# A change to a kernel

A Trainium2 kernel in raw Bass. Each change is traced through the code before it is run; then its result is given, and at the end why.

## The inputs

From the reference program:

~~~python
kernel_name = 'mk_seq_postln_d1_jaxref_r8_a45d28'
_drawn_inputs = setup_inputs
def setup_inputs(seed: int=0):
    np.random.seed(seed)
    _w = jnp.asarray
    def _L0_attn_setup():
        import jax, jax.numpy as jnp
        import numpy as np
        HEADS = 16
        DIM_HEAD = 64
        EPS = 1e-08
        key = jax.random.key(seed)
        ks = jax.random.split(key, 5)
        B, N, D = (2, 256, 128)
        inner = HEADS * DIM_HEAD
        return {'x': jax.random.normal(ks[0], (B, N, D), jnp.float32), 'Wq': jax.random.normal(ks[1], (D, inner), jnp.float32) * D ** (-0.5), 'Wkv': jax.random.normal(ks[2], (D, 2 * inner), jnp.float32) * D ** (-0.5), 'Wo': jax.random.normal(ks[3], (inner, D), jnp.float32) * inner ** (-0.5), 'bo': jax.random.normal(ks[4], (D,), jnp.float32) * 0.02}
    _L0_attn_in = _L0_attn_setup()
    def _L0_ffn_setup():
        import jax, jax.numpy as jnp
        import numpy as np
        DIM = 128
        def _reference_tuple_inner(x, W_r, W_k, W_v, mu_r, mu_k):
            B, T, C = x.shape
            x_prev = jnp.concatenate([jnp.zeros((B, 1, C), x.dtype), x[:, :-1, :]], axis=1)
            xr = mu_r * x + (1.0 - mu_r) * x_prev
            xk = mu_k * x + (1.0 - mu_k) * x_prev
            r = jax.nn.sigmoid(jnp.einsum('btc,dc->btd', xr, W_r))
            k = jnp.einsum('btc,dc->btd', xk, W_k)
            k_act = jnp.square(jax.nn.relu(k))
            out = r * jnp.einsum('btc,dc->btd', k_act, W_v)
            new_state = x[:, -1, :]
            return (out, new_state)
        key = jax.random.key(seed)
        ks = jax.random.split(key, 6)
        B, T, C = (8, 256, DIM)
        x = jax.random.normal(ks[0], (B, T, C), dtype=jnp.float32)
        s = 1.0 / np.sqrt(C)
        W_r = jax.random.uniform(ks[1], (C, C), jnp.float32, -s, s)
        W_k = jax.random.uniform(ks[2], (C, C), jnp.float32, -s, s)
        W_v = jax.random.uniform(ks[3], (C, C), jnp.float32, -s, s)
        mu_r = jax.random.uniform(ks[4], (C,), jnp.float32)
        mu_k = jax.random.uniform(ks[5], (C,), jnp.float32)
        return {'x': x, 'W_r': W_r, 'W_k': W_k, 'W_v': W_v, 'mu_r': mu_r, 'mu_k': mu_k}
    _L0_ffn_in = _L0_ffn_setup()
    _d = {'L0_attn_x': _L0_attn_in['x'], 'L0_attn_Wq': _L0_attn_in['Wq'], 'L0_attn_Wkv': _L0_attn_in['Wkv'], 'L0_attn_Wo': _L0_attn_in['Wo'], 'L0_attn_bo': _L0_attn_in['bo'], 'L0_ffn_W_r': _L0_ffn_in['W_r'], 'L0_ffn_W_k': _L0_ffn_in['W_k'], 'L0_ffn_W_v': _L0_ffn_in['W_v'], 'L0_ffn_mu_r': _L0_ffn_in['mu_r'], 'L0_ffn_mu_k': _L0_ffn_in['mu_k']}
    _x0 = _d['L0_attn_x']
    _d['L0_attn_x'] = jax.random.normal(jax.random.fold_in(jax.random.key(seed), 1), (4, 1024, 128), dtype=_x0.dtype)
    del _x0
    return _d
def setup_inputs(seed=0):
    import zlib
    import numpy as np
    out = dict(_drawn_inputs(seed))
    spreads = {}
    factors = {'L0_attn_bo': 2.765, 'L0_ffn_W_r': 3.168, 'L0_ffn_mu_r': 6.253}
    for name, (base, spread) in spreads.items():
        noise = np.random.default_rng([zlib.crc32(name.encode()), seed]).standard_normal(out[name].shape)
        drawn = base * np.exp(spread * noise) if base else spread * noise
        out[name] = jnp.asarray(drawn.astype(out[name].dtype))
    for name, factor in factors.items():
        out[name] = (out[name] * factor).astype(out[name].dtype)
    return out
~~~

## The kernel

This version passes the check below.

~~~python
from contextlib import ExitStack
import concourse.bass as bass
from concourse import mybir
F32 = mybir.dt.float32
F32R = mybir.dt.float32r
ALU = mybir.AluOpType
ACT = mybir.ActivationFunctionType
P = 128
B, N, C = 4, 1024, 128
HEADS, DH = 16, 64
TILES = N // P
PAIRS = HEADS // 2
ALL_PAIRS = B * PAIRS
SLOTS = 2 * TILES
HALF = N // 2
SCALE = DH ** -0.5
EPS_SUM = 1e-8
EPS_LN = 1e-5
RING = 6
XSLOTS = 3
MASKED = 3.0e38
FIRST_BLOCKS = [t + 1 if t < 4 else (t + 1) // 2 for t in range(TILES)]
QUADS = [(t, j, m) for t, h in enumerate(FIRST_BLOCKS) for j, m in ((0, h), (h, t + 1 - h)) if m]
NQ = len(QUADS)
FIRST_QUAD = [next(n for n, q in enumerate(QUADS) if q[0] == t) for t in range(TILES)] + [NQ]
QK = [("q", 0), ("q", 1), ("k", 0), ("k", 1)]
QK0 = [("q", 0), ("k", 0), ("k", 1), ("q", 1)]
QK_AT = {0: 0, 1: 1, 3: 2, 5: 3}
V_AT = 1
X_AT = 1
OUT_AT = {3: 0, 7: 1}
NORM_AT = {2: 0, 6: 1}
TURN_AT = {0: ((1, 7),), 1: ((0, 0),), 3: ((0, 1), (0, 2)), 5: ((0, 3), (0, 4)), 7: ((0, 5), (0, 6))}
PV_BEFORE = {2: (0, 1, 2), 4: (3, 4, 5, 6, 7)}
PV_OWN = {6: (0, 1, 2, 3)}
SUMS_AT = 1
MIX_AT = 4
def turned_in(p, t):
    return [(p - back, u) for back, u in TURN_AT.get(t, ()) if 0 <= p - back < ALL_PAIRS]
def x_half(p):
    b, r = p // PAIRS + 1, p % PAIRS
    return [(b, r - 1)] if b < B and r in (1, 2) else []
def slot_of(p, t, a):
    return 2 * ((TILES * p + t) % (RING // 2)) + a
NSHARED = 4
UNITS = []
for _p in range(ALL_PAIRS + 1):
    for _t in range(TILES):
        _first = [("qk", _p + 1, 0, QK_AT[_t])] if _t in QK_AT and _p + 1 < ALL_PAIRS else []
        _quads = [[("quad", q, a, n) for q, u in turned_in(_p, _t) for n in range(FIRST_QUAD[u], FIRST_QUAD[u + 1])]
                  for a in range(2)]
        if _t == 0:
            UNITS += _first + _quads[0] + _quads[1]
            continue
        UNITS += _quads[0] + _first
        if _t == V_AT and _p < ALL_PAIRS:
            UNITS += [("v", _p // 2, 0, 2 * (_p % 2) + n) for n in range(2)]
        if _t == X_AT and _p < ALL_PAIRS:
            UNITS += [("x", b, 0, c) for b, c in x_half(_p)]
        if _t in OUT_AT and _p > 0:
            UNITS.append(("out", _p - 1, 0, OUT_AT[_t]))
        UNITS += _quads[1]
        if _t == 2 and _p > 0:
            UNITS.append(("pv", _p - 1, 0, 1))
        if _t == 4 and _p > 0:
            UNITS.append(("pv done", _p - 1, 0, 1))
        if _t == 6 and _p < ALL_PAIRS:
            UNITS.append(("pv", _p, 0, 0))
            UNITS.append(("pv done", _p, 0, 0))
BANK, BANK_BEFORE, _last, _turn = {}, {}, {}, list(range(NSHARED))
for _unit in UNITS:
    if _unit[0] == "pv done":
        _turn.append(BANK[("pv",) + _unit[1:]])
        continue
    BANK[_unit] = _turn.pop(0)
    if BANK[_unit] in _last:
        BANK_BEFORE[_unit] = _last[BANK[_unit]]
    _last[BANK[_unit]] = _unit
    if _unit[0] != "pv":
        _turn.append(BANK[_unit])
def norms_before(b, half):
    return max(2 * b - 1, 0) if half == 0 else min(2 * b + 2, 2 * B - 1)
def at_least(eng, sem, value):
    if value <= 0:
        return
    eng.wait_ge(sem, value)
def build(nc, x, wq, wkv, wo, bo, w_r, w_k, w_v, mu_r, mu_k, out):
    r_dram = nc.dram_tensor("recips", [2, 2, N], F32).ap()
    with ExitStack() as ctx:
        def sb(name, shape, dt=F32):
            return ctx.enter_context(nc.sbuf_tensor(name, shape, dt))
        def psum(name, shape):
            return ctx.enter_context(nc.psum_tensor(name, shape, F32))
        def sem(name):
            return ctx.enter_context(nc.semaphore(name))
        ident = sb("ident", [P, P])
        xs = sb("xs", [P, XSLOTS, 2, N], F32R)
        ws = sb("ws", [P, 3, 2, N], F32R)
        wos = sb("wos", [P, PAIRS, C])
        qs = sb("qs", [P, 2, 2, N], F32R)
        ks = sb("ks", [P, 2, 2, N], F32R)
        vs = sb("vs", [P, 2, TILES, 2, P])
        tile = sb("tile", [P, RING, N])
        neg_max = sb("neg_max", [P, RING])
        sums = sb("sums", [P, 2, 2, TILES])
        sums_eps = sb("sums_eps", [P, 2, 2, TILES])
        recips = sb("recips_sb", [P, 2, 2, TILES])
        pt0 = sb("pt0", [P, 2, 4, HALF])
        pt1 = sb("pt1", [P, 2, 8, HALF])
        ot = sb("ot", [P, N])
        rb = sb("rb", [P, N])
        y = sb("y", [P, B * N])
        x1t = sb("x1t", [P, 1 + N])
        full = [x1t[:, 1:1 + HALF], x1t[:, 1 + HALF:1 + N]]
        bo_col = sb("bo_col", [P, 1])
        small = sb("small", [P, 4])
        eps_col = sb("eps_col", [P, 1])
        ffn_t = sb("ffn_t", [P, 3, C])
        stats = sb("stats", [P, TILES, 6])
        mv = [sb(f"mv{n}", [P, TILES, 2]) for n in range(2)]
        dev = [sb(f"dev{n}", [P, TILES]) for n in range(2)]
        rstd = [sb(f"rstd{n}", [P, TILES]) for n in range(2)]
        ps_s = [psum("ps_s0", [P, N]), psum("ps_s1", [P, N])]
        ps_x = [psum(f"ps_x{n}", [P, HALF]) for n in range(NSHARED)]
        ps_t = [bank[:, :].rearrange("p (b i) -> p b i", b=4) for bank in ps_x]
        idle = pt1[:, :, :, :].rearrange("p a j n -> p (a j n)")
        x_raw = [idle[:, 0:N]] + [y[:, b * N:(b + 1) * N] for b in range(1, B)]
        w_raw = [idle[:, (B + n) * N:(B + n + 1) * N] for n in range(3)]
        w_ffn = idle[:, 7 * N:7 * N + 3 * C].rearrange("p (w c) -> p w c", w=3)
        s_ident = sem("s_ident")
        s_x0raw = [sem(f"s_x0raw{c}") for c in range(2)]
        s_xraw = [sem(f"s_xraw{b}") for b in range(B)]
        s_w0raw = [sem(f"s_w0raw{w}") for w in range(3)]
        s_wraw = sem("s_wraw")
        s_bo = sem("s_bo")
        s_small = sem("s_small")
        s_wo = sem("s_wo")
        s_xturned = sem("s_xturned")
        s_xhi = sem("s_xhi")
        s_xlo = sem("s_xlo")
        s_xy = sem("s_xy")
        s_w0hi = sem("s_w0hi")
        s_w0lo = sem("s_w0lo")
        s_whi = sem("s_whi")
        s_wlo = sem("s_wlo")
        s_proj0 = sem("s_proj0")
        s_hi0 = sem("s_hi0")
        s_lo0 = sem("s_lo0")
        s_proj = sem("s_proj")
        s_full = sem("s_full")
        s_qkhi = sem("s_qkhi")
        s_qklo = sem("s_qklo")
        s_vproj = sem("s_vproj")
        s_vs = sem("s_vs")
        s_scores = sem("s_scores")
        s_evac = sem("s_evac")
        s_masked = sem("s_masked")
        s_exp = sem("s_exp")
        s_turned = [sem("s_turned0"), sem("s_turned1")]
        s_pt = [sem("s_pt0"), sem("s_pt1")]
        s_pv = sem("s_pv")
        s_ot = sem("s_ot")
        s_eps = sem("s_eps")
        s_recip = sem("s_recip")
        s_rdram = sem("s_rdram")
        s_rb = sem("s_rb")
        s_norm = sem("s_norm")
        s_out = sem("s_out")
        s_yadd = sem("s_yadd")
        f_mu = sem("f_mu")
        f_yt = sem("f_yt")
        f_stats = sem("f_stats")
        f_mv = sem("f_mv")
        f_dev = sem("f_dev")
        f_rstd = sem("f_rstd")
        f_x1 = sem("f_x1")
        f_x1t = sem("f_x1t")
        f_x1c = sem("f_x1c")
        f_prev = sem("f_prev")
        f_mix = sem("f_mix")
        f_k = sem("f_k")
        f_relu = sem("f_relu")
        f_act = sem("f_act")
        f_r = sem("f_r")
        f_sig = sem("f_sig")
        f_v = sem("f_v")
        f_gate = sem("f_gate")
        f_sum = sem("f_sum")
        f_fin = sem("f_fin")
        f_w = sem("f_w")
        f_wt = sem("f_wt")
        f_wc = sem("f_wc")
        f_stored = sem("f_stored")
        def tokens(cols):
            return cols.rearrange("p (t c) -> p t c", t=TILES)
        x1 = [tokens(tile[:, n, :]) for n in (0, 1)]
        gate = [tokens(tile[:, n, :]) for n in (2, 3)]
        flat0 = pt0[:, :, :, :].rearrange("p a j n -> p (a j n)")
        mix_r = [flat0[:, n * N:(n + 1) * N] for n in (0, 1)]
        mix_k = [flat0[:, n * N:(n + 1) * N] for n in (2, 3)]
        relu = [idle[:, n * N:(n + 1) * N] for n in (0, 1)]
        fin = [tokens(y[:, b * N:(b + 1) * N]) for b in range(B)]
        block = ctx.enter_context(nc.Block())
        @block.sync
        def _(sp):
            def load_tokens(b, done):
                sp.dma_start(x_raw[b].rearrange("p (t c) -> p t c", t=TILES),
                             x[b, :, :].rearrange("(t p) c -> p t c", p=P)).then_inc(done, 16)
            for c in range(2):
                sp.dma_start(x_raw[0][:, c * HALF:(c + 1) * HALF].rearrange("p (t c) -> p t c", t=4),
                             x[0, c * HALF:(c + 1) * HALF, :].rearrange("(t p) c -> p t c", p=P)
                             ).then_inc(s_x0raw[c], 16)
            sp.dma_start(w_raw[0][:, 2 * P:N], wq[:, 2 * P:N]).then_inc(s_wraw, 16)
            sp.dma_start(w_raw[1][:, 2 * P:N], wkv[:, 2 * P:N]).then_inc(s_wraw, 16)
            sp.dma_start(w_raw[2][:, 2 * P:N], wkv[:, N + 2 * P:2 * N]).then_inc(s_wraw, 16)
            for n, w in enumerate((w_r, w_k, w_v)):
                sp.dma_start(w_ffn[:, n, :], w).then_inc(f_w, 16)
            for b in range(1, B):
                load_tokens(b, s_xraw[b])
            sp.dma_start(wos[:, :, :], wo.rearrange("(a p) c -> p a c", p=P)).then_inc(s_wo, 16)
            sp.dma_start(small[:, 0:1], mu_r.rearrange("(p a) -> p a", a=1)).then_inc(s_small, 16)
            sp.dma_start(small[:, 1:2], mu_k.rearrange("(p a) -> p a", a=1)).then_inc(s_small, 16)
            for p in range(ALL_PAIRS):
                sp.wait_ge(s_recip, p + 1)
                at_least(sp, s_rb, 32 * (p - 1))
                sp.dma_start(r_dram[p % 2, :, :].rearrange("a (p t) -> p a t", p=P),
                             recips[:, p % 2, :, :]).then_inc(s_rdram, 16)
                sp.wait_ge(s_rdram, 16 * (p + 1))
                at_least(sp, s_norm, 2 * p)
                for a in range(2):
                    sp.dma_start(rb[a * DH:(a + 1) * DH, :], r_dram[p % 2, a, :].partition_broadcast(DH)
                                 ).then_inc(s_rb, 16)
            for b in range(B):
                sp.wait_ge(f_fin, b + 1)
                sp.dma_start(out[b, :, :].rearrange("(t p) c -> p t c", p=P), fin[b]).then_inc(f_stored, 16)
            sp.wait_ge(f_stored, 16 * B)
        @block.gpsimd
        def _(pool):
            pool.memset(ident[:, :], 0.0).then_inc(s_ident, 1)
            pool.memset(eps_col[:, :], EPS_LN).then_inc(s_ident, 1)
            pool.memset(x1t[:, 0:1], 0.0).then_inc(s_ident, 1)
            pool.wait_ge(s_ident, 3)
            pool.affine_select(out=ident[:, :], in_=ident[:, :], compare_op=ALU.not_equal, fill=1.0,
                               base=0, pattern=[[-1, P]], channel_multiplier=1).then_inc(s_ident, 1)
            fill = pool.to_reg(MASKED)
            pool.wait_ge(s_wraw, 48)
            for w in range(3):
                pool.tensor_copy(ws[:, w, 0, 2 * P:N], w_raw[w][:, 2 * P:N]).then_inc(s_whi, 1)
                pool.wait_ge(s_whi, w + 1)
                pool.tensor_tensor(ws[:, w, 1, 2 * P:N], w_raw[w][:, 2 * P:N], ws[:, w, 0, 2 * P:N].bitcast(F32),
                                   ALU.subtract).then_inc(s_wlo, 1)
            def split(p, n):
                what, c = QK[n]
                dst = qs if what == "q" else ks
                hi, lo = (dst[:, p % 2, h, c * HALF:(c + 1) * HALF] for h in (0, 1))
                done = 4 * (p - 1) + n
                at_least(pool, s_scores, SLOTS * (p - 1))
                pool.wait_ge(s_full, done + 1)
                pool.tensor_copy(hi, full[n % 2]).then_inc(s_qkhi, 1)
                pool.wait_ge(s_qkhi, done + 1)
                pool.tensor_tensor(lo, full[n % 2], hi.bitcast(F32), ALU.subtract).then_inc(s_qklo, 1)
            def mask(p, t, a):
                slot = 2 * t + a
                block_of = tile[:, slot_of(p, t, a), t * P:(t + 1) * P]
                pool.wait_ge(s_evac, SLOTS * p + slot + 1)
                pool.affine_select(out=block_of, in_=block_of, compare_op=ALU.is_ge, fill=fill, base=0,
                                   pattern=[[-1, P]], channel_multiplier=1).then_inc(s_masked, 1)
            def norm(p, c):
                cols = ot[:, c * HALF:(c + 1) * HALF].rearrange("p (t i) -> p t i", t=4)
                pool.wait_ge(s_ot, 2 * p + c + 1)
                pool.wait_ge(s_rb, 32 * (p + 1))
                pool.tensor_tensor(cols, cols, rb[:, :].rearrange("p (i t) -> p t i", t=TILES)[:, 4 * c:4 * c + 4, :],
                                   ALU.mult).then_inc(s_norm, 1)
            for p in range(ALL_PAIRS + 1):
                for t in range(TILES):
                    if p < ALL_PAIRS:
                        mask(p, t, 0)
                        mask(p, t, 1)
                    if t in NORM_AT and p > 0:
                        norm(p - 1, NORM_AT[t])
                    if t in QK_AT and p + 1 < ALL_PAIRS:
                        split(p + 1, QK_AT[t])
        @block.scalar
        def _(act):
            act.dma_start(w_raw[0][:, 0:2 * P], wq[:, 0:2 * P]).then_inc(s_w0raw[0], 16)
            act.dma_start(w_raw[1][:, 0:2 * P], wkv[:, 0:2 * P]).then_inc(s_w0raw[1], 16)
            act.dma_start(w_raw[2][:, 0:2 * P], wkv[:, N:N + 2 * P]).then_inc(s_w0raw[2], 16)
            act.dma_start(bo_col[:, :], bo.rearrange("(p a) -> p a", a=1)).then_inc(s_bo, 16)
            def high_of_weights(w):
                act.wait_ge(s_w0raw[w], 16)
                act.activation(ws[:, w, 0, 0:2 * P], w_raw[w][:, 0:2 * P], ACT.Copy).then_inc(s_w0hi, 1)
            high_of_weights(0)
            high_of_weights(1)
            for c in range(2):
                act.wait_ge(s_xturned, c + 1)
                act.activation(xs[:, 0, 0, c * HALF:(c + 1) * HALF], ps_s[c][:, 0:HALF], ACT.Copy).then_inc(s_xhi, 1)
            high_of_weights(2)
            for n, (what, c) in enumerate(QK0):
                dst = qs if what == "q" else ks
                act.wait_ge(s_proj0, n + 1)
                act.activation(dst[:, 0, 0, c * HALF:(c + 1) * HALF], ps_x[n % 3][:, :], ACT.Copy
                               ).then_inc(s_hi0, 1)
                if n == 1:
                    act.wait_ge(s_bo, 16)
                    act.wait_ge(s_xlo, 2)
                    for h in range(2):
                        act.activation(y[:, h * HALF:(h + 1) * HALF], ps_s[h][:, 0:HALF], ACT.Identity,
                                       bias=bo_col[:, 0:1]).then_inc(s_xy, 1)
            act.wait_ge(f_wt, 1)
            act.activation(ffn_t[:, :, :], ps_x[3][:, 0:3 * C].rearrange("p (w c) -> p w c", w=3), ACT.Copy
                           ).then_inc(f_wc, 1)
            def take_x(b, c):
                turned = ps_x[BANK["x", b, 0, c]]
                act.wait_ge(s_xturned, 2 * b + c + 1)
                act.activation(xs[:, b % XSLOTS, 0, c * HALF:(c + 1) * HALF], turned[:, :], ACT.Copy
                               ).then_inc(s_xhi, 1)
                act.activation(y[:, b * N + c * HALF:b * N + (c + 1) * HALF], turned[:, :], ACT.Identity,
                               bias=bo_col[:, 0:1]).then_inc(s_xy, 1)
            def deviations(b, half):
                act.wait_ge(f_mv, TILES * norms_before(b, half) + TILES)
                act.activation(dev[half][:, :], mv[half][:, :, 1], ACT.Sqrt, bias=eps_col[:, 0:1]).then_inc(f_dev, 1)
            def tokens_before(b):
                act.wait_ge(f_x1t, b + 1)
                at_least(act, f_mix, 2 * b)
                act.activation(x1t[:, 1:N + 1], ps_s[1][:, :], ACT.Copy).then_inc(f_x1c, 1)
                act.wait_ge(f_x1c, b + 1)
                at_least(act, f_r, 2 * (b - 1))
                for n, mix in enumerate((mix_r, mix_k)):
                    act.activation(mix[b % 2], x1t[:, 0:N], ACT.Copy, scale=small[:, 2 + n:3 + n]
                                   ).then_inc(f_prev, 1)
            def exp_of(p, t, a):
                slot = 2 * t + a
                if t == 0 and a == 0:
                    at_least(act, s_eps, p - 1)
                act.wait_ge(s_masked, SLOTS * p + slot + 1)
                at = slot_of(p, t, a)
                cols = tile[:, at, 0:(t + 1) * P]
                act.activation(cols, cols, ACT.Exp, bias=neg_max[:, at:at + 1], scale=-1.0,
                               accum_out=sums[:, p % 2, a, t:t + 1]).then_inc(s_exp, 1)
            def take_turned(p, t):
                pt, g = (pt0, 0) if t < 4 else (pt1, 1)
                for n in range(FIRST_QUAD[t], FIRST_QUAD[t + 1]):
                    _, j, m = QUADS[n]
                    if n in (0, FIRST_QUAD[4]):
                        at_least(act, s_pv, 2 * (p - 1) + g + 1)
                    if p == 0 and n == FIRST_QUAD[4]:
                        act.wait_ge(s_wlo, 3)
                        act.wait_ge(f_wt, 1)
                    act.wait_ge(s_turned[0], NQ * p + n + 1)
                    act.activation(pt[:, 0, j:j + m, (t - 4 * g) * P:(t - 4 * g + 1) * P],
                                   ps_t[BANK["quad", p, 0, n]][:, 0:m, :], ACT.Copy).then_inc(s_pt[0], 1)
            def take_qk(p, n):
                done = 4 * (p - 1) + n
                act.wait_ge(s_proj, done + 1)
                at_least(act, s_qklo, done - 1)
                act.activation(full[n % 2], ps_x[BANK["qk", p, 0, n]][:, :], ACT.Copy).then_inc(s_full, 1)
            def take_v(i, n):
                act.wait_ge(s_vproj, 4 * i + n + 1)
                at_least(act, s_pv, 4 * (i - 1))
                act.activation(vs[:, i % 2, 2 * n:2 * n + 2, :, :],
                               ps_x[BANK["v", i, 0, n]][:, :].rearrange("p (t e c) -> p t e c", t=2, e=2), ACT.Copy
                               ).then_inc(s_vs, 1)
            def take_values(p, g):
                act.wait_ge(s_pv, 2 * p + g + 1)
                at_least(act, s_out, 2 * (p - 1) + g + 1)
                act.activation(ot[:, g * HALF:(g + 1) * HALF], ps_x[BANK["pv", p, 0, g]][:, :], ACT.Copy).then_inc(s_ot, 1)
            for p in range(ALL_PAIRS + 1):
                for t in range(TILES):
                    if t == 5 and p > 0:
                        take_values(p - 1, 1)
                    if t == 7 and p < ALL_PAIRS:
                        take_values(p, 0)
                    if t == 0 and p + 1 < ALL_PAIRS:
                        take_qk(p + 1, 0)
                    for q, u in turned_in(p, t):
                        take_turned(q, u)
                    if t > 0 and t in QK_AT and p + 1 < ALL_PAIRS:
                        take_qk(p + 1, QK_AT[t])
                    if t == V_AT and p < ALL_PAIRS:
                        take_v(p // 2, 2 * (p % 2))
                        take_v(p // 2, 2 * (p % 2) + 1)
                    if t == X_AT and p < ALL_PAIRS:
                        for b, c in x_half(p):
                            take_x(b, c)
                    if p < ALL_PAIRS:
                        exp_of(p, t, 0)
                        exp_of(p, t, 1)
                    if p == ALL_PAIRS and t == SUMS_AT:
                        deviations(0, 0)
                    if p == ALL_PAIRS and t == MIX_AT:
                        act.wait_ge(s_qklo, 4 * (ALL_PAIRS - 1))
                        act.wait_ge(f_mu, 1)
                        tokens_before(0)
            for b in range(1, B + 1):
                if b < B:
                    deviations(b, 0)
                for c in range(2):
                    act.wait_ge(f_k, 2 * (b - 1) + c + 1)
                    act.activation(relu[(b - 1) % 2][:, c * HALF:(c + 1) * HALF], ps_x[c][:, :], ACT.Relu
                                   ).then_inc(f_relu, 1)
                for c, bank in enumerate((ps_x[2], ps_x[3])):
                    act.wait_ge(f_r, 2 * (b - 1) + c + 1)
                    act.activation(gate[(b - 1) % 2][:, 4 * c:4 * c + 4, :],
                                   bank[:, :].rearrange("p (t c) -> p t c", t=4), ACT.Sigmoid).then_inc(f_sig, 1)
                if b < B:
                    tokens_before(b)
                deviations(b - 1, 1)
        @block.vector
        def _(dve):
            def low_of_weights(w):
                dve.wait_ge(s_w0hi, w + 1)
                dve.tensor_tensor(ws[:, w, 1, 0:2 * P], w_raw[w][:, 0:2 * P], ws[:, w, 0, 0:2 * P].bitcast(F32),
                                  ALU.subtract).then_inc(s_w0lo, 1)
            low_of_weights(0)
            low_of_weights(1)
            for c in range(2):
                cols = slice(c * HALF, (c + 1) * HALF)
                dve.wait_ge(s_xhi, c + 1)
                dve.tensor_tensor(xs[:, 0, 1, cols], ps_s[c][:, 0:HALF], xs[:, 0, 0, cols].bitcast(F32), ALU.subtract
                                  ).then_inc(s_xlo, 1)
            for n, (what, c) in enumerate(QK0):
                dst = qs if what == "q" else ks
                hi, lo = (dst[:, 0, h, c * HALF:(c + 1) * HALF] for h in (0, 1))
                dve.wait_ge(s_hi0, n + 1)
                dve.tensor_tensor(lo, ps_x[n % 3][:, :], hi.bitcast(F32), ALU.subtract).then_inc(s_lo0, 1)
            low_of_weights(2)
            def low_of_tokens(b, c):
                cols = slice(c * HALF, (c + 1) * HALF)
                dve.wait_ge(s_xy, 2 * b + c + 1)
                dve.tensor_tensor(xs[:, b % XSLOTS, 1, cols], ps_x[BANK["x", b, 0, c]][:, :],
                                  xs[:, b % XSLOTS, 0, cols].bitcast(F32), ALU.subtract).then_inc(s_xlo, 1)
            def evacuate(p, t, a):
                q, u = (p, t - 3) if t >= 3 else (p - 1, t + TILES - 3)
                at_least(dve, s_turned[a], NQ * q + FIRST_QUAD[u + 1])
                dve.wait_ge(s_scores, SLOTS * p + 2 * t + a + 1)
                at = slot_of(p, t, a)
                dve.tensor_scalar(tile[:, at, :], ps_s[a][:, :], -SCALE, None, ALU.mult, ALU.min,
                                  accum_out=neg_max[:, at:at + 1]).then_inc(s_evac, 1)
            def take_turned(p, t):
                pt, g = (pt0, 0) if t < 4 else (pt1, 1)
                for n in range(FIRST_QUAD[t], FIRST_QUAD[t + 1]):
                    _, j, m = QUADS[n]
                    if n in (0, FIRST_QUAD[4]):
                        at_least(dve, s_pv, 2 * (p - 1) + g + 1)
                    if p == 0 and n == FIRST_QUAD[4]:
                        dve.wait_ge(s_wlo, 3)
                        dve.wait_ge(f_wt, 1)
                    dve.wait_ge(s_turned[1], NQ * p + n + 1)
                    dve.tensor_copy(pt[:, 1, j:j + m, (t - 4 * g) * P:(t - 4 * g + 1) * P],
                                    ps_t[BANK["quad", p, 1, n]][:, 0:m, :]).then_inc(s_pt[1], 1)
            def recips_of(p):
                dve.wait_ge(s_exp, SLOTS * (p + 1))
                dve.tensor_scalar(sums_eps[:, p % 2, :, :], sums[:, p % 2, :, :], EPS_SUM, None, ALU.add
                                  ).then_inc(s_eps, 1)
                at_least(dve, s_rdram, 16 * (p - 1))
                dve.wait_ge(s_eps, p + 1)
                dve.reciprocal(recips[:, p % 2, :, :], sums_eps[:, p % 2, :, :]).then_inc(s_recip, 1)
            def add_out(p, c):
                b = p // PAIRS
                cols = y[:, b * N + c * HALF:b * N + (c + 1) * HALF]
                dve.wait_ge(s_out, 2 * p + c + 1)
                dve.tensor_tensor(cols, cols, ps_x[BANK["out", p, 0, c]][:, :], ALU.add).then_inc(s_yadd, 1)
            def moments(b, half, src):
                done = TILES * norms_before(b, half)
                for t in range(TILES):
                    dve.bn_stats(stats[:, t, :], src[:, t, :]).then_inc(f_stats, 1)
                for t in range(TILES):
                    dve.wait_ge(f_stats, done + t + 1)
                    dve.bn_aggr(mv[half][:, t, :], stats[:, t, :]).then_inc(f_mv, 1)
            def normed(b, half, dst, src, done):
                n = norms_before(b, half) + 1
                dve.wait_ge(f_dev, n)
                dve.reciprocal(rstd[half][:, :], dev[half][:, :]).then_inc(f_rstd, 1)
                dve.wait_ge(f_rstd, n)
                for t in range(TILES):
                    ins = dve.tensor_scalar(dst[:, t, :], src[:, t, :], mv[half][:, t, 0:1], rstd[half][:, t:t + 1],
                                            ALU.subtract, ALU.mult)
                ins.then_inc(done, 1)
            def first_moments(b):
                dve.wait_ge(f_yt, b + 1)
                moments(b, 0, tokens(ps_s[0][:, :]))
            def mixes(b):
                for n, mix in enumerate((mix_r, mix_k)):
                    dve.wait_ge(f_prev, 2 * b + n + 1)
                    dve.scalar_tensor_tensor(out=mix[b % 2], in0=x1t[:, 1:N + 1], scalar=small[:, n:n + 1],
                                             in1=mix[b % 2], op0=ALU.mult, op1=ALU.add).then_inc(f_mix, 1)
            for p in range(ALL_PAIRS + 1):
                for t in range(TILES):
                    if p < ALL_PAIRS:
                        evacuate(p, t, 0)
                        evacuate(p, t, 1)
                    if t == 0 and p > 0:
                        recips_of(p - 1)
                    if t == X_AT and p < ALL_PAIRS:
                        for b, c in x_half(p):
                            low_of_tokens(b, c)
                    if t in OUT_AT and p > 0:
                        add_out(p - 1, OUT_AT[t])
                    for q, u in turned_in(p, t):
                        take_turned(q, u)
                    if p == ALL_PAIRS and t == SUMS_AT:
                        first_moments(0)
                        normed(0, 0, x1[0], tokens(ps_s[0][:, :]), f_x1)
                    if p == ALL_PAIRS and t == MIX_AT:
                        dve.wait_ge(s_small, 32)
                        dve.tensor_scalar(small[:, 2:4], small[:, 0:2], -1.0, 1.0, ALU.mult, ALU.add
                                          ).then_inc(f_mu, 1)
                        mixes(0)
            for b in range(1, B + 1):
                q = (b - 1) % 2
                if b < B:
                    first_moments(b)
                for c in range(2):
                    dve.wait_ge(f_relu, 2 * (b - 1) + c + 1)
                    cols = relu[q][:, c * HALF:(c + 1) * HALF]
                    dve.scalar_tensor_tensor(out=cols, in0=ps_x[c][:, :], scalar=0.0, in1=cols,
                                             op0=ALU.max, op1=ALU.mult).then_inc(f_act, 1)
                if b < B:
                    normed(b, 0, x1[b % 2], tokens(ps_s[0][:, :]), f_x1)
                for c in range(2):
                    dve.wait_ge(f_sig, 2 * (b - 1) + c + 1)
                    dve.wait_ge(f_v, 2 * (b - 1) + c + 1)
                    part = gate[q][:, 4 * c:4 * c + 4, :]
                    dve.tensor_tensor(part, part, ps_x[c][:, :].rearrange("p (t c) -> p t c", t=4), ALU.mult
                                      ).then_inc(f_gate, 1)
                dve.wait_ge(f_gate, 2 * b)
                dve.tensor_tensor(gate[q], gate[q], x1[q], ALU.add).then_inc(f_sum, 1)
                dve.wait_ge(f_sum, b)
                moments(b - 1, 1, gate[q])
                if b < B:
                    mixes(b)
                normed(b - 1, 1, fin[b - 1], gate[q], f_fin)
        @block.tensor
        def _(pe):
            mm = nc.tensor.matmul
            turn = nc.tensor.transpose
            terms = ((0, 0), (1, 0), (0, 1))
            pe.wait_ge(s_ident, 4)
            def project_qk(p, what, c, bank, done):
                b, r = divmod(p, PAIRS)
                for m, (wh, xh) in enumerate(terms):
                    ins = mm(bank[:, :], ws[:, "qk".index(what), wh, r * P:(r + 1) * P],
                             xs[:, b % XSLOTS, xh, c * HALF:(c + 1) * HALF], start=(m == 0), stop=(m == 2))
                ins.then_inc(done, 1)
            def project_v(i, n, bank):
                b, r = divmod(2 * i, PAIRS)
                for t in range(2):
                    at = slice((2 * n + t) * P, (2 * n + t + 1) * P)
                    for m, (wh, xh) in enumerate(terms):
                        ins = mm(bank[:, 2 * t * P:2 * (t + 1) * P], xs[:, b % XSLOTS, xh, at],
                                 ws[:, 2, wh, r * P:(r + 2) * P], start=(m == 0), stop=(m == 2))
                ins.then_inc(s_vproj, 1)
            def turn_x(b, c, bank):
                for t in range(4):
                    ins = turn(bank[:, t * P:(t + 1) * P], x_raw[b][:, (4 * c + t) * P:(4 * c + t + 1) * P], ident[:, :])
                ins.then_inc(s_xturned, 1)
            for c in range(2):
                pe.wait_ge(s_x0raw[c], 16)
                turn_x(0, c, ps_s[c])
            pe.wait_ge(s_w0lo, 2)
            for n, (what, c) in enumerate(QK0):
                pe.wait_ge(s_xlo, c + 1)
                if n >= 3:
                    pe.wait_ge(s_lo0, n - 2)
                project_qk(0, what, c, ps_x[n % 3], s_proj0)
            pe.wait_ge(f_w, 48)
            for n in range(3):
                ins = turn(ps_x[3][:, n * C:(n + 1) * C], w_ffn[:, n, :], ident[:, :])
            ins.then_inc(f_wt, 1)
            pe.wait_ge(s_lo0, 4)
            pe.wait_ge(f_wc, 1)
            def drained(unit):
                if unit not in BANK_BEFORE:
                    return
                kind, p, a, n = BANK_BEFORE[unit]
                if kind == "quad":
                    pe.wait_ge(s_pt[a], NQ * p + n + 1)
                elif kind == "qk":
                    pe.wait_ge(s_full, 4 * (p - 1) + n + 1)
                elif kind == "v":
                    pe.wait_ge(s_vs, 4 * p + n + 1)
                elif kind == "pv":
                    pe.wait_ge(s_ot, 2 * p + n + 1)
                elif kind == "x":
                    pe.wait_ge(s_xy, 2 * p + n + 1)
                    pe.wait_ge(s_xlo, 2 * p + n + 1)
                else:
                    pe.wait_ge(s_yadd, 2 * p + n + 1)
            def scores(p, t):
                if t == 0 and p > 0:
                    pe.wait_ge(s_qklo, 4 * p)
                if p == 0 and t == 0:
                    pe.wait_ge(s_xy, 2)
                at_least(pe, s_evac, SLOTS * p + 2 * t)
                for c in range(2):
                    for m, (kh, qh) in enumerate(terms):
                        for a in range(2):
                            rows = slice(a * DH, (a + 1) * DH)
                            ins = mm(ps_s[a][:, c * HALF:(c + 1) * HALF], qs[rows, p % 2, qh, t * P:(t + 1) * P],
                                     ks[rows, p % 2, kh, c * HALF:(c + 1) * HALF], start=(m == 0), stop=(m == 2))
                            if c == 1 and m == 2:
                                ins.then_inc(s_scores, 1)
            def qk_of(p, t):
                if p >= ALL_PAIRS or t not in QK_AT:
                    return
                b, r = divmod(p, PAIRS)
                n = QK_AT[t]
                unit = ("qk", p, 0, n)
                if p == 2 and n == 0:
                    pe.wait_ge(s_wlo, 3)
                if r == 0 and n == 0:
                    pe.wait_ge(s_xlo, 2 * b + 2)
                drained(unit)
                project_qk(p, *QK[n], ps_x[BANK[unit]], s_proj)
            def v_of(p, n):
                unit = ("v", p // 2, 0, 2 * (p % 2) + n)
                if p == 0 and n == 0:
                    pe.wait_ge(s_w0lo, 3)
                drained(unit)
                project_v(p // 2, 2 * (p % 2) + n, ps_x[BANK[unit]])
            def turn_tile(p, t, a):
                pe.wait_ge(s_exp, SLOTS * p + 2 * t + a + 1)
                for n in range(FIRST_QUAD[t], FIRST_QUAD[t + 1]):
                    _, j, m = QUADS[n]
                    unit = ("quad", p, a, n)
                    drained(unit)
                    for b in range(m):
                        ins = turn(ps_t[BANK[unit]][:, b, :], tile[:, slot_of(p, t, a), (j + b) * P:(j + b + 1) * P],
                                   ident[:, :])
                    ins.then_inc(s_turned[a], 1)
            def values(p, g, js):
                pt = (pt0, pt1)[g]
                bank = ps_x[BANK["pv", p, 0, g]]
                final = 4 * g + 3
                if js[0] == 0:
                    for a in range(2):
                        pe.wait_ge(s_pt[a], NQ * p + FIRST_QUAD[4 * g + 4])
                    drained(("pv", p, 0, g))
                pe.wait_ge(s_vs, 4 * (p // 2) + js[-1] // 2 + 1)
                for j in js:
                    off = max(j - 4 * g, 0) * P
                    for a in range(2):
                        ins = mm(bank[a * DH:(a + 1) * DH, off:HALF], vs[:, p // 2 % 2, j, p % 2, a * DH:(a + 1) * DH],
                                 pt[:, a, j, off:HALF], start=(j == 0), stop=(j == final))
                if js[-1] == final:
                    ins.then_inc(s_pv, 1)
            def project_out(p, c):
                unit = ("out", p, 0, c)
                pe.wait_ge(s_norm, 2 * p + c + 1)
                if p == 0 and c == 0:
                    pe.wait_ge(s_wo, 16)
                drained(unit)
                mm(ps_x[BANK[unit]][:, :], wos[:, p % PAIRS, :], ot[:, c * HALF:(c + 1) * HALF], start=True, stop=True
                   ).then_inc(s_out, 1)
            def turn_sums(b):
                pe.wait_ge(s_yadd, 2 * PAIRS * (b + 1))
                at_least(pe, f_x1, b)
                for t in range(TILES):
                    ins = turn(ps_s[0][:, t * P:(t + 1) * P], y[:, b * N + t * P:b * N + (t + 1) * P], ident[:, :])
                ins.then_inc(f_yt, 1)
            def turn_normed(b):
                pe.wait_ge(f_x1, b + 1)
                at_least(pe, f_x1c, b)
                for t in range(TILES):
                    ins = turn(ps_s[1][:, t * P:(t + 1) * P], x1[b % 2][:, t, :], ident[:, :])
                ins.then_inc(f_x1t, 1)
            for p in range(ALL_PAIRS + 1):
                for t in range(TILES):
                    if p < ALL_PAIRS:
                        scores(p, t)
                    if t == 0:
                        qk_of(p + 1, t)
                    for q, u in turned_in(p, t):
                        turn_tile(q, u, 0)
                    if t > 0:
                        qk_of(p + 1, t)
                    if t == V_AT and p < ALL_PAIRS:
                        v_of(p, 0)
                        v_of(p, 1)
                    if t == X_AT and p < ALL_PAIRS:
                        for b, c in x_half(p):
                            unit = ("x", b, 0, c)
                            drained(unit)
                            pe.wait_ge(s_xraw[b], 16)
                            turn_x(b, c, ps_x[BANK[unit]])
                    if t in OUT_AT and p > 0:
                        project_out(p - 1, OUT_AT[t])
                    for q, u in turned_in(p, t):
                        turn_tile(q, u, 1)
                    if t in PV_BEFORE and p > 0:
                        values(p - 1, 1, PV_BEFORE[t])
                    if t in PV_OWN and p < ALL_PAIRS:
                        values(p, 0, PV_OWN[t])
                    if p == ALL_PAIRS and t == SUMS_AT:
                        pe.wait_ge(s_evac, SLOTS * ALL_PAIRS)
                        turn_sums(0)
                    if p == ALL_PAIRS and t == MIX_AT:
                        turn_normed(0)
            for b in range(1, B + 1):
                q = (b - 1) % 2
                if b < B:
                    turn_sums(b)
                if b == 1:
                    for a in range(2):
                        pe.wait_ge(s_pt[a], NQ * ALL_PAIRS)
                    pe.wait_ge(s_yadd, 2 * ALL_PAIRS)
                    pe.wait_ge(s_ot, 2 * ALL_PAIRS)
                pe.wait_ge(f_mix, 2 * b)
                at_least(pe, f_gate, 2 * (b - 1))
                for c in range(2):
                    mm(ps_x[c][:, :], ffn_t[:, 1, :], mix_k[q][:, c * HALF:(c + 1) * HALF], start=True, stop=True
                       ).then_inc(f_k, 1)
                at_least(pe, f_sig, 2 * (b - 1))
                for c, bank in enumerate((ps_x[2], ps_x[3])):
                    for t in range(4):
                        ins = mm(bank[:, t * P:(t + 1) * P], mix_r[q][:, (4 * c + t) * P:(4 * c + t + 1) * P],
                                 ffn_t[:, 0, :], start=True, stop=True)
                    ins.then_inc(f_r, 1)
                for c in range(2):
                    pe.wait_ge(f_act, 2 * (b - 1) + c + 1)
                    for t in range(4):
                        ins = mm(ps_x[c][:, t * P:(t + 1) * P], relu[q][:, (4 * c + t) * P:(4 * c + t + 1) * P],
                                 ffn_t[:, 2, :], start=True, stop=True)
                    ins.then_inc(f_v, 1)
                if b < B:
                    turn_normed(b)
_INS = ["L0_attn_x", "L0_attn_Wq", "L0_attn_Wkv", "L0_attn_Wo", "L0_attn_bo",
        "L0_ffn_W_r", "L0_ffn_W_k", "L0_ffn_W_v", "L0_ffn_mu_r", "L0_ffn_mu_k"]
def kernel(**inputs):
    import numpy as np
    import concourse.bacc as bacc
    from concourse.bass_utils import run_bass_kernel_spmd
    nc = bacc.Bacc("TRN2", target_bir_lowering=False, num_devices=1)
    arrays, args = {}, []
    for name in _INS:
        a = np.ascontiguousarray(inputs[name])
        arrays[f"in_{name}"] = a
        args.append(nc.dram_tensor(f"in_{name}", a.shape, mybir.dt.from_np(a.dtype), kind="ExternalInput").ap())
    out = nc.dram_tensor("out", (B, N, C), F32, kind="ExternalOutput").ap()
    build(nc, *args, out)
    return run_bass_kernel_spmd(nc, [arrays], core_ids=[0]).results[0]["out"]
~~~

## The check

Each version is built for the chip and then run in the instruction-level simulator with its race detector on. The run must end, and the outputs must be finite and agree with the reference within bounds. A version can fail by a data race, a semaphore race, a deadlock, NaN or inf, wrong values, a read of memory that it has not written, or a refusal by the build. The simulator fills memory that was never written with NaN and refuses most reads of bytes that still belong to an earlier tile.

## Change 1, to the kernel above

~~~diff
--- before.py
+++ after.py
@@ -25,12 +25,12 @@
 FIRST_QUAD = [next(n for n, q in enumerate(QUADS) if q[0] == t) for t in range(TILES)] + [NQ]
 QK = [("q", 0), ("q", 1), ("k", 0), ("k", 1)]
 QK0 = [("q", 0), ("k", 0), ("k", 1), ("q", 1)]
-QK_AT = {0: 0, 1: 1, 3: 2, 5: 3}
-V_AT = 1
-X_AT = 1
+SPLIT_AT = {0: 0, 1: 1, 3: 2, 5: 3}
+V_AT = {1: 0, 3: 1}
+X_AT = 5
 OUT_AT = {3: 0, 7: 1}
 NORM_AT = {2: 0, 6: 1}
-TURN_AT = {0: ((1, 7),), 1: ((0, 0),), 3: ((0, 1), (0, 2)), 5: ((0, 3), (0, 4)), 7: ((0, 5), (0, 6))}
+TURN_AT = {1: ((1, 7), (0, 0)), 3: ((0, 1), (0, 2)), 5: ((0, 3), (0, 4)), 7: ((0, 5), (0, 6))}
 PV_BEFORE = {2: (0, 1, 2), 4: (3, 4, 5, 6, 7)}
 PV_OWN = {6: (0, 1, 2, 3)}
 SUMS_AT = 1
@@ -46,15 +46,13 @@
 UNITS = []
 for _p in range(ALL_PAIRS + 1):
     for _t in range(TILES):
-        _first = [("qk", _p + 1, 0, QK_AT[_t])] if _t in QK_AT and _p + 1 < ALL_PAIRS else []
         _quads = [[("quad", q, a, n) for q, u in turned_in(_p, _t) for n in range(FIRST_QUAD[u], FIRST_QUAD[u + 1])]
                   for a in range(2)]
-        if _t == 0:
-            UNITS += _first + _quads[0] + _quads[1]
-            continue
-        UNITS += _quads[0] + _first
-        if _t == V_AT and _p < ALL_PAIRS:
-            UNITS += [("v", _p // 2, 0, 2 * (_p % 2) + n) for n in range(2)]
+        if _t == 0 and _p + 1 < ALL_PAIRS:
+            UNITS += [("qk", _p + 1, 0, n) for n in range(4)]
+        UNITS += _quads[0]
+        if _t in V_AT and _p < ALL_PAIRS:
+            UNITS.append(("v", _p // 2, 0, 2 * (_p % 2) + V_AT[_t]))
         if _t == X_AT and _p < ALL_PAIRS:
             UNITS += [("x", b, 0, c) for b, c in x_half(_p)]
         if _t in OUT_AT and _p > 0:
@@ -111,7 +109,8 @@
         rb = sb("rb", [P, N])
         y = sb("y", [P, B * N])
         x1t = sb("x1t", [P, 1 + N])
-        full = [x1t[:, 1:1 + HALF], x1t[:, 1 + HALF:1 + N]]
+        full = [x1t[:, 1 + n * HALF:1 + (n + 1) * HALF].rearrange("p (j n) -> p j n", j=2) for n in range(2)]
+        full += [pt1[:, n, 6:8, 0:2 * P] for n in range(2)]
         bo_col = sb("bo_col", [P, 1])
         small = sb("small", [P, 4])
         eps_col = sb("eps_col", [P, 1])
@@ -146,6 +145,7 @@
         s_proj0 = sem("s_proj0")
         s_hi0 = sem("s_hi0")
         s_lo0 = sem("s_lo0")
+        s_phase = sem("s_phase")
         s_proj = sem("s_proj")
         s_full = sem("s_full")
         s_qkhi = sem("s_qkhi")
@@ -252,13 +252,14 @@
             def split(p, n):
                 what, c = QK[n]
                 dst = qs if what == "q" else ks
-                hi, lo = (dst[:, p % 2, h, c * HALF:(c + 1) * HALF] for h in (0, 1))
+                hi, lo = (dst[:, p % 2, h, c * HALF:(c + 1) * HALF].rearrange("p (j n) -> p j n", j=2)
+                          for h in (0, 1))
                 done = 4 * (p - 1) + n
                 at_least(pool, s_scores, SLOTS * (p - 1))
                 pool.wait_ge(s_full, done + 1)
-                pool.tensor_copy(hi, full[n % 2]).then_inc(s_qkhi, 1)
+                pool.tensor_copy(hi, full[n]).then_inc(s_qkhi, 1)
                 pool.wait_ge(s_qkhi, done + 1)
-                pool.tensor_tensor(lo, full[n % 2], hi.bitcast(F32), ALU.subtract).then_inc(s_qklo, 1)
+                pool.tensor_tensor(lo, full[n], hi.bitcast(F32), ALU.subtract).then_inc(s_qklo, 1)
             def mask(p, t, a):
                 slot = 2 * t + a
                 block_of = tile[:, slot_of(p, t, a), t * P:(t + 1) * P]
@@ -278,8 +279,8 @@
                         mask(p, t, 1)
                     if t in NORM_AT and p > 0:
                         norm(p - 1, NORM_AT[t])
-                    if t in QK_AT and p + 1 < ALL_PAIRS:
-                        split(p + 1, QK_AT[t])
+                    if t in SPLIT_AT and p + 1 < ALL_PAIRS:
+                        split(p + 1, SPLIT_AT[t])
         @block.scalar
         def _(act):
             act.dma_start(w_raw[0][:, 0:2 * P], wq[:, 0:2 * P]).then_inc(s_w0raw[0], 16)
@@ -352,8 +353,9 @@
             def take_qk(p, n):
                 done = 4 * (p - 1) + n
                 act.wait_ge(s_proj, done + 1)
-                at_least(act, s_qklo, done - 1)
-                act.activation(full[n % 2], ps_x[BANK["qk", p, 0, n]][:, :], ACT.Copy).then_inc(s_full, 1)
+                at_least(act, s_qklo, done - 3)
+                act.activation(full[n], ps_x[BANK["qk", p, 0, n]][:, :].rearrange("p (j n) -> p j n", j=2), ACT.Copy
+                               ).then_inc(s_full, 1)
             def take_v(i, n):
                 act.wait_ge(s_vproj, 4 * i + n + 1)
                 at_least(act, s_pv, 4 * (i - 1))
@@ -371,14 +373,12 @@
                     if t == 7 and p < ALL_PAIRS:
                         take_values(p, 0)
                     if t == 0 and p + 1 < ALL_PAIRS:
-                        take_qk(p + 1, 0)
+                        for n in range(4):
+                            take_qk(p + 1, n)
                     for q, u in turned_in(p, t):
                         take_turned(q, u)
-                    if t > 0 and t in QK_AT and p + 1 < ALL_PAIRS:
-                        take_qk(p + 1, QK_AT[t])
-                    if t == V_AT and p < ALL_PAIRS:
-                        take_v(p // 2, 2 * (p % 2))
-                        take_v(p // 2, 2 * (p % 2) + 1)
+                    if t in V_AT and p < ALL_PAIRS:
+                        take_v(p // 2, 2 * (p % 2) + V_AT[t])
                     if t == X_AT and p < ALL_PAIRS:
                         for b, c in x_half(p):
                             take_x(b, c)
@@ -542,6 +542,18 @@
                     ins = mm(bank[:, :], ws[:, "qk".index(what), wh, r * P:(r + 1) * P],
                              xs[:, b % XSLOTS, xh, c * HALF:(c + 1) * HALF], start=(m == 0), stop=(m == 2))
                 ins.then_inc(done, 1)
+            def project_both(p, first, phase):
+                b, r = divmod(p, PAIRS)
+                what, _ = QK[first]
+                for m, (wh, xh) in enumerate(terms):
+                    for h in range(2):
+                        n = first + (h + phase) % 2
+                        c, rows = QK[n][1], slice(h * DH, (h + 1) * DH)
+                        ins = mm(ps_x[BANK["qk", p, 0, n]][:, :], ws[rows, "qk".index(what), wh, r * P:(r + 1) * P],
+                                 xs[rows, b % XSLOTS, xh, c * HALF:(c + 1) * HALF],
+                                 start=(phase == 0 and m == 0), stop=(phase == 1 and m == 2))
+                        if m == 2:
+                            ins.then_inc(s_proj if phase else s_phase, 1)
             def project_v(i, n, bank):
                 b, r = divmod(2 * i, PAIRS)
                 for t in range(2):
@@ -600,18 +612,19 @@
                                      ks[rows, p % 2, kh, c * HALF:(c + 1) * HALF], start=(m == 0), stop=(m == 2))
                             if c == 1 and m == 2:
                                 ins.then_inc(s_scores, 1)
-            def qk_of(p, t):
-                if p >= ALL_PAIRS or t not in QK_AT:
-                    return
+            def qk_of(p):
                 b, r = divmod(p, PAIRS)
-                n = QK_AT[t]
-                unit = ("qk", p, 0, n)
-                if p == 2 and n == 0:
+                if p == 2:
                     pe.wait_ge(s_wlo, 3)
-                if r == 0 and n == 0:
+                if r == 0:
                     pe.wait_ge(s_xlo, 2 * b + 2)
-                drained(unit)
-                project_qk(p, *QK[n], ps_x[BANK[unit]], s_proj)
+                for first in (0, 2):
+                    drained(("qk", p, 0, first))
+                    drained(("qk", p, 0, first + 1))
+                    project_both(p, first, 0)
+                for first in (0, 2):
+                    pe.wait_ge(s_phase, 4 * (p - 1) + first + 2)
+                    project_both(p, first, 1)
             def v_of(p, n):
                 unit = ("v", p // 2, 0, 2 * (p % 2) + n)
                 if p == 0 and n == 0:
@@ -668,15 +681,12 @@
                 for t in range(TILES):
                     if p < ALL_PAIRS:
                         scores(p, t)
-                    if t == 0:
-                        qk_of(p + 1, t)
+                    if t == 0 and p + 1 < ALL_PAIRS:
+                        qk_of(p + 1)
                     for q, u in turned_in(p, t):
                         turn_tile(q, u, 0)
-                    if t > 0:
-                        qk_of(p + 1, t)
-                    if t == V_AT and p < ALL_PAIRS:
-                        v_of(p, 0)
-                        v_of(p, 1)
+                    if t in V_AT and p < ALL_PAIRS:
+                        v_of(p, V_AT[t])
                     if t == X_AT and p < ALL_PAIRS:
                         for b, c in x_half(p):
                             unit = ("x", b, 0, c)
~~~

### Trace

Step 1, the diff by hunk.
- Constants: `QK_AT` becomes `SPLIT_AT`, `V_AT` becomes a dict, `X_AT` moves from 1 to 5, and tile (p-1, 7) is turned at t=1 instead of t=0.
- `UNITS`: four "qk" units at t=0 and one "v" each at t=1 and t=3, which alters `BANK` and `BANK_BEFORE` over the four `ps_x` banks.
- `full`: four entries shaped [P,2,256], two in `x1t` and two in `pt1[:, n, 6:8, 0:2*P]`.
- New semaphore `s_phase`.
- Pool `split`: reads `full[n]` through a 3-D view.
- Scalar `take_qk`: waits `done - 3` and writes `full[n]`, all four at t=0. `take_v` runs once at t=1 and once at t=3.
- PE: `project_both` uses 64-row halves in two phases, and `qk_of` calls it. The `v_of` calls are spread.

Step 2, the bytes of the new `full` entries. `pt1` is [P,2,8,512], so `full[2]` covers flat elements 3072..3327 and 3584..3839, and `full[3]` covers 7168..7423 and 7680..7935. Does a turned tile write there? Tile 5 writes j 0..5 in columns 128..255, tile 6 writes j 0..6 in columns 256..383, and tile 7 writes j 0..7 in columns 384..511. Nothing writes j=6 or 7 in columns 0..255. `values` reads from `off = max(j - 4 * g, 0) * P`, which is 256 for j=6 and 384 for j=7. The regions stay apart.

Step 3, startup aliases. `w_ffn` is `idle[:, 7*N:7*N+384]`, flat 7168..7551, which overlaps `full[3]`. Its DMAs are awaited by `pe.wait_ge(f_w, 48)`, the PE transposes then raise `f_wt`, and ScalarE executes `act.wait_ge(f_wt, 1)` before the pair loop, ahead of any `take_qk`. `w_raw[2]` ends at 7168, and `relu` takes 0..2047. No overlap is left unordered.

Step 4, reuse of `full[n]`. For pair p, `done - 3` is 4(p-1)+n-3 = 4(p-2)+n+1, exactly the `s_qklo` count of split (p-1, n). For p=2, n=0 that is 1. Pool does the splits at t=0, 1, 3 and 5 of the preceding pair, so the value arrives. At the end, `act.wait_ge(s_qklo, 4 * (ALL_PAIRS - 1))` = 124 still covers `x1t` before `tokens_before(0)`.

Step 5, bank assignment. Can a "pv" hold a bank when four "qk" units are popped? The (p-1, 1) "pv" is held from t=2 to t=4, and the (p, 0) one is returned at once at t=6. At t=0, `_turn` therefore holds four entries and the four "qk" units get distinct banks. Their predecessors are the four a=1 quads of tiles 5 and 6, drained by VectorE at t=7 of the preceding pair. VectorE does not need the projections to get there, so no cycle forms. The PE order qk, a=0 quads, v, x, out, a=1 quads matches `UNITS`.

Step 6, the moved turn. `evacuate(p, 2)` reuses the slots of (p-1, 7), which is now turned at t=1, before `scores(p, 2)` on PE. `evacuate(p, 3)` needs (p, 0), also turned at t=1. `values(p-1, 1)` starts at t=2 after both `s_pt` waits. At p=32, tile (31,7) sits in slots 0 and 1, since 255 mod 3 is 0. `x1[0]` is slot 0 and is written only after `f_yt`, raised by PE transposes that follow that turn. MATMULs complete in program order, so this holds.

Step 7, the moved V and X. `values(p, 0)` at t=6 for even p needs `s_vs` 4i+2, reached with the t=3 unit. The t=4 half for (p-1, 1) needs 4i+4, reached at t=3 of the odd pair. The x halves at r=1 and r=2, t=5, precede `s_xlo` 2b+2 at pair 8b-1. These counts are met.

Step 8, `project_both`, phase 0. For first=0, h=0 sends rows 0..63 to the bank of n=0 and h=1 sends rows 64..127 to the bank of n=1. `s_phase` rises by one per bank, to 4 for pair 1. The waits in `qk_of` are 2 for first=0 and 4 for first=2. Phase 1 puts the opposite row tile in each bank. The Trainium skill's PSUM page states that different row tiles may not access one bank at once; the `s_phase` waits separate them, and within a phase the banks differ. `start` is true only in phase 0, m=0, so phase 1 adds onto the partial sum. Operand partitions agree, both starting at 0 or 64.

Step 9, phase 1's completion signal. With phase=1, `n = first + (h + phase) % 2` gives h=0 → n=first+1 and h=1 → n=first. The last matmuls (m=2) are issued in this order for pair 1:
- bank of n=1, `s_proj` becomes 1
- bank of n=0, `s_proj` becomes 2
- bank of n=3, `s_proj` becomes 3
- bank of n=2, `s_proj` becomes 4

The consumer waits `act.wait_ge(s_proj, done + 1)` with done = 4(p-1)+n. For p=1, n=0 it waits for 1, which is the increment of bank n=1. The final matmul into bank n=0 comes after that increment. ScalarE may therefore read `ps_x[BANK["qk", 1, 0, 0]]` while PE's m=2, h=1 matmul is still writing it.

Does another wait close this? `s_qklo` with done - 3 = -3 is skipped, and otherwise concerns Pool. `s_phase` is never awaited by ScalarE. No other line between them names that matmul. In-order PE completion does not help, because the awaited increment is the earlier one. For n=1 the wait is 2, which is safe. For n=2 the wait is 3, again one short, and the same happens in middle pair 16 (waits 61 and 63) and last pair 31 (waits 121 and 123).

Step 10, the remainder. `s_proj` values are monotone and the full four arrive, so nothing hangs. The `rearrange` views are equal in shape on both sides, [P,2,256]. No `QK_AT` use remains in the changed queues. The added space is nil, since `full` only aliases existing tensors.

Step 11, weighing. The one fault found is the swapped order of the `s_proj` increments against the reader's count. It arises at p=0, t=0, for pair 1's first projection, and recurs for n=0 and n=2 of every later pair. It is an unordered PE write against a ScalarE read of the same PSUM bank, visible to the race detector whatever the timing. It would be met before any comparison of values. The forecast is a data race.

Verdict before the run: it fails with a data race (chance of passing: 4 in 100).

### Result

The version failed with a data race.

~~~text
PsumBankConflict: PSUM bank conflict (core 0): Activation READ(ps_x0) and the earlier PE WRITE(ps_x0) both use PSUM bank 4, partitions 0-31, and nothing orders them: the earlier instruction is PE instruction #53 and engine Activation is only synchronized with PE instructions through #52.
Prior Instruction I-8002 :  PE Matmult out=[dt.float32@ps_x0_set:[[512, 128], [1, 512]]] in=[dt.float32r@xs_set+394240:[[6144, 64], [1, 512]], dt.float32r@ws_set+393344:[[6144, 64], [1, 128]]] start_tensor_calc=False stop_tensor_calc=True tile_size=(64, 128) tile_position=(64, 0)  update:S[s_proj]++1
Current Instruction I-2180 : ACT Activation wait:S[s_proj]>=1 out=[dt.float32@x1t_set+1:[[1025, 128], [1, 512]]] in=[dt.float32@ps_x0_set:[[512, 128], [1, 512]], 0, 1, 0] func=ActivationFunctionType.Copy  update:S[s_full]++1
~~~

## Trying a fix

Step 9 found it: `s_proj>=1` is raised by the matmul into the bank of n=1, PE instruction #52, while I-8002, #53 with `tile_position=(64, 0)`, still writes `ps_x0`, which I-2180 reads. Phase 1 must finish n=first before n=first+1.

~~~diff
--- before.py
+++ after.py
@@ -547,5 +547,5 @@
                 what, _ = QK[first]
                 for m, (wh, xh) in enumerate(terms):
-                    for h in range(2):
+                    for h in (phase, 1 - phase):
                         n = first + (h + phase) % 2
                         c, rows = QK[n][1], slice(h * DH, (h + 1) * DH)
~~~

Phase 1 now takes h=1 first, so the m=2 increments of `s_proj` follow banks n=0, 1, 2, 3, as `take_qk` counts them. Phase 0 keeps its order, row halves still pair with the same banks, and each `s_phase` wait covers both banks written next. Counts and space are unchanged. What remains is a second fault hidden so far, in the aliased `full` buffers or the moved turns; the recounted waits speak against one. Chance of passing: 88 in 100.

The patched version passed the check.

The run confirms that the increments now fit the waits in `take_qk`; the patched version was not run on a chip. The patch cures the fault by reordering matmuls within phase 1; it adds no wait and takes back no part of the change. The cause's "must finish n=first before n=first+1" is too strong: `take_qk` could instead wait for one count more at n=0 and n=2.

## Why change 1 failed

The rule is that a reader's count must not be reached before the last matmul into the bank that it reads has completed; the increment may come from that matmul or from one that completes after it, as for n=1 here. It follows from the message and from the Trainium skill's PSUM page: a TensorE write and a ScalarE read on one bank and quadrant at once raise `PSUM_COLLISION`. The passing kernel finished projections in order of n, one increment each. A chip would be exposed to wrong data, or to a sum missing its last term.

The trace in hindsight. The forecast was right. Step 9 decided it, and its later values recount: 61 and 63 for pair 16, 121 and 123 for pair 31.

Step 5 is false for pair 1: "Their predecessors are the four a=1 quads of tiles 5 and 6". Those units are the first in `UNITS`, so `BANK_BEFORE` has no entry for them; the startup waits `pe.wait_ge(s_lo0, 4)` and `pe.wait_ge(f_wc, 1)` cover the banks. For later pairs the words hold.

The patched version keeps the `full[2]` and `full[3]` aliases, the moved turn, the V and X units and the two phases. Its pass showed no second fault in them under the checker.

To carry over. When a change interleaves accumulation groups over several PSUM banks under one counting semaphore, list which bank's last matmul makes each increment and compare that with the count each reader waits for.
